# A change to a kernel

A Trainium2 kernel in raw Bass. Each change is traced through the code before it is run; then its result is given, and at the end why.

## The inputs

From the reference program:

~~~python
kernel_name = 'mk_recurrent_d1_jaxref_r8_e7a584'
_drawn_inputs = setup_inputs
def setup_inputs(seed: int=0):
    np.random.seed(seed)
    _w = jnp.asarray
    def _L0_attn_setup():
        import jax, jax.numpy as jnp
        import numpy as np
        DIM = 512
        N_HEADS = 32
        HEAD_DIM = DIM // N_HEADS
        key = jax.random.key(seed)
        k0, k1, k2, k3, k4 = jax.random.split(key, 5)
        B, T = (2, 256)
        x = jax.random.normal(k0, (B, T, DIM), dtype=jnp.float32)
        s = 1.0 / np.sqrt(DIM)
        wq = jax.random.normal(k1, (DIM, DIM), dtype=jnp.float32) * s
        wk = jax.random.normal(k2, (DIM, HEAD_DIM), dtype=jnp.float32) * s
        wv = jax.random.normal(k3, (DIM, HEAD_DIM), dtype=jnp.float32) * s
        wo = jax.random.normal(k4, (DIM, DIM), dtype=jnp.float32) * s
        return {'x': x, 'wq': wq, 'wk': wk, 'wv': wv, 'wo': wo}
    _L0_attn_in = _L0_attn_setup()
    def _L0_ffn_setup():
        import jax, jax.numpy as jnp
        import numpy as np
        THRESHOLD = 3.0
        def _ste_quant_rows(a):
            scale = jnp.max(jnp.abs(a), axis=-1, keepdims=True) / 127.0
            scale = jnp.maximum(scale, 1e-08)
            q = jnp.clip(jnp.round(a / scale), -127.0, 127.0) * scale
            return a + jax.lax.stop_gradient(q - a)
        def _linear8bit(x, W, b):
            col_max = jnp.max(jnp.abs(x), axis=tuple(range(x.ndim - 1)))
            outlier = col_max > THRESHOLD
            x_in = jnp.where(outlier, 0.0, x)
            x_out = jnp.where(outlier, x, 0.0)
            y = _ste_quant_rows(x_in) @ _ste_quant_rows(W).T
            y = y + x_out @ W.T + b
            return y
        key = jax.random.key(seed)
        k1, k2, k3, k4, k5 = jax.random.split(key, 5)
        dim1, dim2 = (512, 2048)
        x = jax.random.normal(k1, (4, 256, dim1), dtype=jnp.float32)
        W1 = jax.random.normal(k2, (dim2, dim1), dtype=jnp.float32) * 0.02
        b1 = jax.random.normal(k3, (dim2,), dtype=jnp.float32) * 0.01
        W2 = jax.random.normal(k4, (dim1, dim2), dtype=jnp.float32) * 0.02
        b2 = jax.random.normal(k5, (dim1,), dtype=jnp.float32) * 0.01
        return {'x': x, 'W1': W1, 'b1': b1, 'W2': W2, 'b2': b2}
    _L0_ffn_in = _L0_ffn_setup()
    _d = {'L0_attn_x': _L0_attn_in['x'], 'L0_attn_wq': _L0_attn_in['wq'], 'L0_attn_wk': _L0_attn_in['wk'], 'L0_attn_wv': _L0_attn_in['wv'], 'L0_attn_wo': _L0_attn_in['wo'], 'L0_ffn_W1': _L0_ffn_in['W1'], 'L0_ffn_b1': _L0_ffn_in['b1'], 'L0_ffn_W2': _L0_ffn_in['W2'], 'L0_ffn_b2': _L0_ffn_in['b2']}
    _x0 = _d['L0_attn_x']
    _d['L0_attn_x'] = jax.random.normal(jax.random.fold_in(jax.random.key(seed), 1), (4, 512, 512), dtype=_x0.dtype)
    del _x0
    return _d
def setup_inputs(seed=0):
    import zlib
    import numpy as np
    out = dict(_drawn_inputs(seed))
    spreads = {}
    factors = {'L0_ffn_b1': 64.0, 'L0_ffn_b2': 62.185}
    for name, (base, spread) in spreads.items():
        noise = np.random.default_rng([zlib.crc32(name.encode()), seed]).standard_normal(out[name].shape)
        drawn = base * np.exp(spread * noise) if base else spread * noise
        out[name] = jnp.asarray(drawn.astype(out[name].dtype))
    for name, factor in factors.items():
        out[name] = (out[name] * factor).astype(out[name].dtype)
    return out
~~~

## The kernel

This version passes the check below. Parts that the changes do not touch are left out, as marked.

~~~python
from contextlib import ExitStack
import concourse.bass as bass
from concourse import mybir
ALU = mybir.AluOpType
ACT = mybir.ActivationFunctionType
AX_X = mybir.AxisListType.X
F32 = mybir.dt.float32
F32R = mybir.dt.float32r
BF16 = mybir.dt.bfloat16
P = 128
BANK = 512
LN_EPS = 1e-5
THRESHOLD = 3.0
QMAX = 127.0
SCALE_MIN = 1e-8
MAGIC = 12582912.0
SPARE, RUN, STEP = 100, 5, 2.0 ** 25
def block_layernorm_attention_ffn(nc, x, wq, wk, wv, wo, W1, b1, W2, b2, out):
    B, T, D = x.shape
    HD = wk.shape[1]
    H = D // HD
    F = W1.shape[0]
    N = B * T
    KT = D // P
    NT = N // P
    QT = T // P
    FT = F // P
    HPF = P // HD
    U = B * KT
# ... lines 30 to 32 left out
    out_rows = out.rearrange("b t d -> (b t) d")
    xn_d = nc.dram_tensor("xn_scratch", (N, D), F32, kind="Internal").ap()
    xe_d = nc.dram_tensor("xe_scratch", (N, D), F32, kind="Internal").ap()
# ... lines 36 to 38 left out
    w2t_d = nc.dram_tensor("w2t_scratch", (FT, P, D), F32, kind="Internal").ap()
    with ExitStack() as whole:
        def sem(name):
            return whole.enter_context(nc.semaphore(name))
        def sb_in(ctx):
            return lambda name, shape, dt=F32: ctx.enter_context(nc.sbuf_tensor(name, shape, dt))
# ... lines 45 to 61 stand in the diff
        wol = sa("wol", [P, KT, D], F32R)
        km = sa("km", [P, B, 2, T], F32R)
        ks = sa("ks", [P, B, 2, T], F32R)
        vones = sa("vones", [P, B, QT, 2 * HD])
        stack = [sa("stack0", [P, NPAIR, T], F32R)]
        later_q = sa("later_q", [P, P])
        def fill_spare(i):
            spare = slice(6 * HD, P)
            return nc.gpsimd.tensor_copy(stack[i][spare, :, :].rearrange("r h (j k) -> r (h j) k", k=P),
                                         later_q[spare, :].rearrange("r (o k) -> r o k", o=1)
# ... lines 72 to 84 stand in the diff
        wo_in = xa[:, 0:KT, :]
        kvf, kvh, kvl = ob[:, 0, :], ob[:, 1, :], w1t_0[:, :]
        bnst = sp_("bnst", [P, NT, 6])
        mv = sp_("mv", [P, NT, 2])
        ve = sp_("ve", [P, NT])
        sd = sp_("sd", [P, NT])
        rstd = sp_("rstd", [P, NT])
        nt_ = sp_("newton", [P, NT])
# ... lines 93 to 152 left out
        with nc.Block() as block:
# ... lines 154 to 186 left out
            def _(pool):
# ... lines 188 to 192 left out
                nc.gpsimd.memset(wkvh[:, :, 6 * HD:7 * HD].bitcast(F32), 0.0).then_inc(s_wkvz, 1)
                nc.gpsimd.memset(wkvl[:, :, 6 * HD:7 * HD].bitcast(F32), 0.0).then_inc(s_wkvz, 1)
# ... lines 195 to 204 left out
                for n, lo, size, v in bands:
# ... lines 206 to 209 left out
                                                 fill=0.0, base=lo + size - 1, pattern=[[0, 1]],
                                                 channel_multiplier=-1))
# ... lines 212 to 218 stand in the diff
                    step(nc.gpsimd.memset(tile[:, :], 0.0))
# ... lines 220 to 229 left out
                for g in range(B):
# ... lines 231 to 233 left out
                    for p in range(2):
                        nc.gpsimd.tensor_tensor(ks[:, g, p, :], km[:, g, p, :].bitcast(F32),
                                                cols[:, 4 + p:5 + p].broadcast_to([P, T]), ALU.add).then_inc(s_ks, 1)
# ... lines 237 to 387 left out
            def _(pe):
# ... lines 389 to 402 left out
                for kind, g, k in a_order:
                    xh, xl = xth[g % 2], xtl[g % 2]
                    dst = bank((kind, g, k))
# ... lines 406 to 444 left out
                    if kind == "b1":
                        pe.wait_ge(s_wload["b1"], 16)
                        nc.tensor.transpose(dst[:, 0:FT], b1_in[:, :], ident[0:FT, 0:FT]).then_inc(s_pa, 1)
                    if kind == "magic":
                        pe.wait_ge(s_magc, 1)
                        for c in range(KT):
                            last = nc.tensor.matmul(dst[:, P * c:P * (c + 1)], ones_b[:, :], diag[:, c, :],
# ... lines 452 to 454 left out
        stack += [sa(f"stack{i}", [P, NPAIR, T], F32R) for i in (1, 2)]
        NP_ = NPAIR * sum(T - P * k for k in range(QT))
        probs = [sa(f"probs{p}", [P, NP_]) for p in range(2)]
# ... lines 458 to 470 stand in the diff
        w1_rec = sa("w1_rec", [P, 2])
        xs = sa("xs", [P, 3])
        MAXB, STB, PVB, MISCB = (0, 1, 2), (3, 4, 5), 6, 7
        NMAX, NST = len(MAXB), len(STB)
# ... lines 475 to 477 left out
        BANKS = [(0, 0, 1), (0, 1, 1), (0, 2, 1), (0, 3, 1), (1, 0, 1), (1, 1, 1), (1, 2, 1), (1, 3, 1),
                 (2, 0, 2), (2, 2, 2), (3, 0, 4)]
        NB = len(BANKS)
        KT_END = [4, 8, 10, 11]
        GROUPS = [(0, 1), (2, 3)]
        NG = len(GROUPS)
        s_sm = [sem(f"stack_maxima{i}") for i in range(3)]
# ... lines 485 to 488 left out
        s_exp = sem("exp_done")
        s_msk = sem("probs_masked")
        s_pv = sem("pv_done")
# ... lines 492 to 500 left out
        s_obs = [sem(f"projected_stored{i}") for i in range(2)]
        s_obt = sem("projected_tail_stored")
        s_xl = sem("xn_tile_loaded")
        s_xm = sem("x_inliers_ready")
# ... lines 505 to 507 left out
        s_xes = sem("x_quantized_stored")
# ... lines 509 to 511 left out
        s_tt = sem("tail_rows_transposed")
        s_w1n = [sem(f"w1_loaded{i}") for i in range(2)]
# ... lines 514 to 519 stand in the diff
        MAX_AT = 3
        STEPS = CH * (U + 3) + LAG
# ... lines 522 to 524 left out
        XLOAD_AT, XMASK_AT, XSCALE_AT, XROUND_AT, XBACK_AT, XSTORE_AT = -1, 15, 21, 25, 26, 30
# ... lines 526 to 535 left out
        def unit_at(g, at):
            t = g - CH - LAG - at
            return t // CH if t % CH == 0 and 0 <= t < CH * U else -1
        def maximized(g, after):
            t = g - after
            return t // CH - 1 if t > 0 and t % CH == 0 and t // CH <= U else -1
        def projected(g, after=0):
# ... lines 543 to 546 left out
                    return (b, *table[t])
            return (-1, -1, -1)
# ... lines 549 to 554 stand in the diff
        def tail_tile(g, after=0):
            i, r = divmod(g - after - CH * U - 1, TAIL_STEP)
            return i if r == 0 and 0 <= i < EARLY else -1
        misc = []
        for g in range(STEPS):
            if maximized(g, MAX_AT) >= 0:
                misc.append(("m", maximized(g, MAX_AT), 0))
# ... lines 562 to 567 left out
        def pv_count(u, p, group):
            return NG * (2 * u + p) + group + 1
# ... lines 570 to 573 left out
        with nc.Block() as block:
            def evict(act, b, j):
# ... lines 576 to 578 left out
                if i >= 2 and i not in TAIL_OUT:
                    act.wait_ge(s_obs[i % 2], 16 * min(i // 2, (NT - QT) // 2))
                nc.scalar.copy(projected_rows(i), ps[:, bank_of(("o", b, j)), :]).then_inc(s_ob, 1)
            def quantize_x(dve, i, part):
                if part == 0:
# ... lines 584 to 586 left out
                    nc.vector.tensor_reduce(xs[:, 0:1], xm[:, :], AX_X, ALU.max,
                                            apply_absolute_value=True).then_inc(s_xst, 1)
# ... lines 589 to 601 left out
            def _(sp):
                def queries(u):
                    if u >= 3:
                        sp.wait_ge(s_st, 2 * NB * (u - 2))
                    stack_queries(sp, u)
                def maxima(u):
# ... lines 608 to 610 left out
                    sp.dma_start(stack[u % 3][6 * HD:6 * HD + 4, :, :].bitcast(F32),
                                 mhl[:, :].bitcast(F32)).then_inc(s_sm[u % 3], 16)
                queries(1)
                queries(2)
                for g in range(STEPS):
# ... lines 616 to 620 left out
                    u = unit_at(g, XSTORE_AT)
                    if u >= 0:
                        sp.wait_ge(s_xe, u + 1)
                        sp.dma_start(xe_d[P * u:P * (u + 1), :], xm[:, :]).then_inc(s_xes, 16)
                    i = tail_tile(g, -5)
                    if i >= 0:
                        sp.wait_ge(s_xes, 16 * (i + 1))
# ... lines 628 to 636 stand in the diff
                    if maximized(g, MAX_AT + 2) >= 0:
                        maxima(maximized(g, MAX_AT + 2))
                    b, j, k = projected(g, 2)
                    if b >= 0 and k == KT - 1:
                        n = QT * b + j
                        sp.wait_ge(s_ob, n + 1)
# ... lines 643 to 649 stand in the diff
                    fill_spare(i).then_inc(s_z, 1)
                    pool.wait_ge(s_z, i + 1)
                for g in range(STEPS):
                    u = unit_at(g, XMASK_AT)
                    if u >= 0:
                        pool.wait_ge(s_xl, 16 * (u + 1))
                        if u:
                            pool.wait_ge(s_xes, 16 * u)
                        nc.gpsimd.tensor_tensor(xm[:, :], xi[:, :], inlier_row[:, :],
                                                ALU.mult).then_inc(s_xm, 1)
                    u = unit_at(g, XROUND_AT)
                    if u >= 0:
                        pool.wait_ge(s_xt, u + 1)
                        nc.gpsimd.tensor_tensor(xm[:, :], xm[:, :], magic_row[:, :],
                                                ALU.subtract).then_inc(s_xr, 1)
                    if unit_at(g, W1_ROUND_AT) == U - 1:
                        pool.wait_ge(s_w1m, 1)
                        nc.gpsimd.tensor_tensor(w1t_0[:, :], w1t_0[:, :], magic_row[:, :],
                                                ALU.subtract).then_inc(s_w1r, 1)
# ... lines 669 to 692 left out
            def _(act):
                for g in range(STEPS):
                    u, s_ = scored(g)
                    if 0 <= u < U and s_ < 2 * NB:
# ... lines 697 to 701 left out
                        if u:
                            act.wait_ge(s_pv, pv_count(u - 1, p, group_of(kt)))
                        o = P_OFF[kt] + h0 * w
                        nc.scalar.activation(probs[p][:, o:o + nh * w], ps[:, STB[n % NST], 0:nh * w],
                                             ACT.Exp).then_inc(s_exp, 1)
# ... lines 707 to 711 left out
                    u = unit_at(g, XBACK_AT)
# ... lines 713 to 715 left out
                    if maximized(g, MAX_AT + 1) >= 0:
                        u = maximized(g, MAX_AT + 1)
                        n = misc_at[("m", u, 0)]
                        act.wait_ge(s_mf, n + 1)
# ... lines 720 to 725 stand in the diff
                    i = tail_tile(g, 1)
                    if i >= 0:
                        act.wait_ge(s_tt, i + 1)
                        nc.scalar.copy(big_h[:, :, P * i:P * (i + 1)],
                                       ps[:, MAXB[i % NMAX], :].rearrange("p (k t) -> p k t", k=KT)).then_inc(s_xh, 1)
            @block.vector
            def _(dve):
# ... lines 733 to 738 left out
                def normalize(u, part):
                    if part == 0:
                        dve.wait_ge(s_pv, pv_count(u, 0, NG - 1))
# ... lines 742 to 745 left out
                    if part == 1:
                        dve.wait_ge(s_pv, pv_count(u, 1, NG - 1))
# ... lines 748 to 759 left out
                for g in range(STEPS):
                    if g < CH * U:
# ... lines 762 to 767 left out
                        if m == 3:
                            src = bank.rearrange("p (s a k) -> p s a k", s=2, a=2)
                            dst = mine[:, QT:QT + 2, :].rearrange("p s (a h) -> p s a h", a=2)[:, :, :, hp]
                        else:
# ... lines 772 to 774 left out
                            dst = mine[:, qt, :].rearrange("p (a h) -> p a h", a=2)[:, p0:p0 + npar, hp]
# ... lines 776 to 787 left out
                    if i >= 0:
                        dve.wait_ge(s_xh, i + 1)
                        nc.vector.tensor_tensor(big_l[:, :, P * i:P * (i + 1)],
                                                ps[:, MAXB[i % NMAX], :].rearrange("p (k t) -> p k t", k=KT),
                                                big_h[:, :, P * i:P * (i + 1)].bitcast(F32),
                                                ALU.subtract).then_inc(s_xlo, 1)
                    if unit_at(g, W1_SCALE_AT) == U - 1:
                        dve.wait_ge(s_w1n[0], 16)
                        nc.vector.tensor_reduce(w1_rec[:, 0:1], xi[:, :], AX_X, ALU.max,
                                                apply_absolute_value=True).then_inc(s_w1st, 1)
                        dve.wait_ge(s_w1st, 1)
                        nc.vector.tensor_scalar(w1_scale[:, 0:1], w1_rec[:, 0:1], 1.0 / QMAX, SCALE_MIN, ALU.mult,
                                                ALU.max).then_inc(s_w1st, 1)
                        dve.wait_ge(s_w1st, 2)
                        nc.vector.reciprocal(w1_rec[:, 1:2], w1_scale[:, 0:1]).then_inc(s_w1st, 1)
                        dve.wait_ge(s_w1st, 3)
# ... lines 804 to 809 stand in the diff
                        if u >= 2:
# ... lines 811 to 814 left out
                        nc.vector.tensor_tensor(row_hl[:, u % 2, :, 1, :], whole, high, ALU.subtract).then_inc(s_rl, 1)
            @block.tensor
            def _(pe):
                def max_piece(u, c):
# ... lines 819 to 827 left out
                    for qt, own, p0, npar in PIECES[m]:
# ... lines 829 to 831 left out
                        if m == 1:
                            dst = bank.rearrange("p (a k) -> p a k", a=2)[:, :, keys]
                        else:
                            dst = bank[:, o:o + npar * w].rearrange("p (a k) -> p a k", a=npar)
# ... lines 836 to 873 left out
                def project(b, j, k):
                    dst = ps[:, bank_of(("o", b, j)), :]
# ... lines 876 to 887 left out
                def maxima(u):
                    pe.wait_ge(s_rl, u + 1)
                    dst = misc_bank(("m", u, 0))
# ... lines 891 to 895 left out
                for g in range(STEPS):
# ... lines 897 to 909 left out
                    if i >= 0:
                        pe.wait_ge(s_tr[i % 2], 16 * (i // 2 + 1))
                        if i < NMAX:
                            pe.wait_ge(s_red, CH * U)
                        else:
                            pe.wait_ge(s_xlo, i - NMAX + 1)
                        for k in range(KT):
# ... lines 917 to 952 stand in the diff
        s_he = sem("h_evicted")
        s_hst = [sem(f"h_stored{i}") for i in range(2)]
        s_cm = sem("feature_max_step")
        s_c2 = sem("feature_magic_ready")
# ... lines 957 to 972 stand in the diff
        with nc.Block() as block:
# ... lines 974 to 978 left out
            def h_tile(f):
                return hs[f % 2][:, :] if f < SPILL else h_on[:, f - SPILL, :]
# ... lines 981 to 1002 stand in the diff
                    j, part = divmod(f, KT)
                    sp.wait_ge(s_w2ev, f + 1)
                    sp.dma_start(w2t_d[KT * part:KT * (part + 1), :, P * j:P * (j + 1)].rearrange("q p o -> p q o"),
                                 w2e[f % 2][:, :].rearrange("p (q o) -> p q o", q=KT)).then_inc(s_w2st_d[f % 2], 16)
                    if part == KT - 1 and j + 1 < KT:
                        sp.dma_start(w2n[:, :], W2[P * (j + 1):P * (j + 2), :]).then_inc(s_w2n, 16)
                    if f < SPILL:
                        sp.wait_ge(s_he, NC * (f + 1))
                        sp.dma_start(h_d[f, :, :], hs[f % 2][:, :]).then_inc(s_hst[f % 2], 16)
                for i in range(2):
                    sp.wait_ge(s_w2st_d[i], 16 * FT // 2)
                    sp.wait_ge(s_hst[i], 16 * ((SPILL + 1 - i) // 2))
            @block.gpsimd
            def _(pool):
                nc.gpsimd.memset(absmax[:, :], 0.0).then_inc(s_acc, 1)
                def round_w1(f):
                    pool.wait_ge(s_w1m, f + 1)
                    nc.gpsimd.tensor_tensor(w1t[f % 2][:, :], w1t[f % 2][:, :], magic_row[:, :],
                                            ALU.subtract).then_inc(s_w1r, 1)
# ... lines 1022 to 1025 left out
            def _(act):
                def high_w1(f):
                    n = aux_at[("w1", f)]
                    act.wait_ge(s_aux, n + 1)
                    if f >= 2:
                        act.wait_ge(s_hb, NC * (f - 1))
                    nc.scalar.copy(w1h[f % 2][:, :, :].rearrange("p k f -> p (k f)"),
                                   ps[:, 4 + n % 4, :]).then_inc(s_w1hi, 1)
                def high_x(i):
                    n = aux_at[("x", i)]
# ... lines 1036 to 1053 stand in the diff
                        nc.scalar.activation(h_tile(f)[:, BANK * c:BANK * (c + 1)], ps[:, c, :], ACT.Identity,
                                             bias=b1_col[:, f:f + 1], scale=w1_scale[:, f:f + 1]).then_inc(s_he, 1)
                        if c == (0 if f == FT - 1 else 1) and f:
                            abs_h(act, f - 1)
                        if c == 2 and f + 1 < FT:
                            high_w1(f + 1)
# ... lines 1060 to 1067 left out
            def _(dve):
                def scale_w1(f):
                    dve.wait_ge(s_w1n[f % 2], 16 * (f // 2 + 1))
                    nc.vector.tensor_reduce(cst[:, 0:1], w1n[f % 2][:, :], AX_X, ALU.max,
                                            apply_absolute_value=True).then_inc(s_w1st, 1)
                    dve.wait_ge(s_w1st, 3 * f + 1)
                    nc.vector.tensor_scalar(w1_scale[:, f:f + 1], cst[:, 0:1], 1.0 / QMAX, SCALE_MIN, ALU.mult,
                                            ALU.max).then_inc(s_w1st, 1)
# ... lines 1076 to 1082 stand in the diff
                def low_w1(f):
                    n = aux_at[("w1", f)]
                    dve.wait_ge(s_w1hi, f + 1)
                    nc.vector.tensor_tensor(w1l[f % 2][:, :, :].rearrange("p k f -> p (k f)"), ps[:, 4 + n % 4, :],
                                            w1h[f % 2][:, :, :].rearrange("p k f -> p (k f)").bitcast(F32),
                                            ALU.subtract).then_inc(s_w1lo, 1)
                def low_x(i):
                    n = aux_at[("x", i)]
                    dve.wait_ge(s_xh, i + 1)
                    nc.vector.tensor_tensor(big_l[:, :, P * i:P * (i + 1)],
                                            ps[:, 4 + n % 4, :].rearrange("p (k t) -> p k t", k=KT),
                                            big_h[:, :, P * i:P * (i + 1)].bitcast(F32),
# ... lines 1095 to 1107 stand in the diff
                    dve.wait_ge(s_he, NC * (f + 1))
                    nc.vector.tensor_reduce(inl2[:, f:f + 1], h_tile(f), AX_X, ALU.max,
                                            apply_absolute_value=True).then_inc(s_cm, 1)
                    dve.wait_ge(s_cm, f + 1)
                    nc.vector.tensor_scalar(magic2[:, f:f + 1], inl2[:, f:f + 1], THRESHOLD, MAGIC, ALU.is_le,
                                            ALU.mult).then_inc(s_c2, 1)
                    nc.vector.tensor_scalar(inl2[:, f:f + 1], inl2[:, f:f + 1], THRESHOLD, None,
                                            ALU.is_le).then_inc(s_c2, 1)
                def accumulate_max(f):
# ... lines 1117 to 1134 stand in the diff
                    if f:
                        accumulate_max(f - 1)
                f = FT - 1
                for c in range(NC):
                    dve.wait_ge(s_he, NC * f + c + 1)
                    nc.vector.tensor_reduce(cmax[:, c:c + 1], h_tile(f)[:, BANK * c:BANK * (c + 1)], AX_X,
                                            ALU.max, apply_absolute_value=True).then_inc(s_cm, 1)
                dve.wait_ge(s_cm, f + NC)
                nc.vector.tensor_reduce(inl2[:, f:f + 1], cmax[:, :], AX_X, ALU.max).then_inc(s_cm, 1)
                dve.wait_ge(s_cm, f + NC + 1)
                nc.vector.tensor_scalar(magic2[:, f:f + 1], inl2[:, f:f + 1], THRESHOLD, MAGIC, ALU.is_le,
                                        ALU.mult).then_inc(s_c2, 1)
# ... lines 1147 to 1155 left out
            def _(pe):
                def aux_bank(use):
                    n = aux_at[use]
                    if n >= 4:
                        kind, i = aux[n - 4]
                        pe.wait_ge({"x": s_xlo, "w1": s_w1lo, "w2": s_w2ev}[kind], i + 1)
# ... lines 1162 to 1170 stand in the diff
                    dst = aux_bank(("w1", f))
                    pe.wait_ge(s_w1r, f + 1)
                    for k in range(KT):
                        last = nc.tensor.transpose(dst[:, P * k:P * (k + 1)], w1t[f % 2][:, P * k:P * (k + 1)],
                                                   ident[:, :])
                    last.then_inc(s_aux, 1)
                def transpose_w2(f):
                    j, part = divmod(f, KT)
                    dst = aux_bank(("w2", f))
                    pe.wait_ge(s_w2s, j + 1)
                    for q in range(KT):
# ... lines 1182 to 1195 stand in the diff
                            pe.wait_ge(s_xlo, QT * (c + 1))
                        if f:
                            pe.wait_ge(s_he, NC * (f - 1) + c + 1)
                        t = slice(BANK * c, BANK * (c + 1))
                        dst = ps[:, c, :]
                        for k in range(KT):
                            nc.tensor.matmul(dst, w1h[f % 2][:, k, :], big_h[:, k, t], start=(k == 0), stop=False)
                            nc.tensor.matmul(dst, w1h[f % 2][:, k, :], big_l[:, k, t], start=False, stop=False)
# ... lines 1204 to 1206 left out
                for kind, i in aux[-4:]:
                    pe.wait_ge({"x": s_xlo, "w1": s_w1lo, "w2": s_w2ev}[kind], i + 1)
# ... lines 1209 to 1217 left out
        HALF = N // 2
# ... lines 1219 to 1236 left out
        HT = HALF // P
        ab4 = absmax[:, :].rearrange("p (i d) -> p i d", i=4)
        yb = [ab4[:, i, :] for i in range(4)] + [yb2[:, i, :] for i in range(4)]
# ... lines 1240 to 1263 left out
        s_sol = [sem(f"attended_loaded{i}") for i in range(LB)]
# ... lines 1265 to 1271 stand in the diff
            if i < HT:
                return sob[i % LB][:, :], xb[i % LB][:, :]
            return h_on[:, i - HT, 0:D], h_on[:, i - HT, D:2 * D]
        def round_multiplied(engine, m):
            hf, kk = divmod(m, FT)
            if kk == FT - 1:
                engine.wait_ge(s_sum, HT * (hf + 1))
            else:
                engine.wait_ge(s_mm, (FT - 1) * hf + kk + 1)
        with nc.Block() as block:
            @block.sync
            def _(sp):
# ... lines 1284 to 1294 left out
                def load_last(i):
                    if LB <= i < HT:
                        sp.wait_ge(s_z, i - LB + 1)
                    if i == HT:
                        sp.wait_ge(s_q1, FT + ON)
                    loaded = s_sol[i % LB] if i < HT else s_late[i - HT]
                    so_to, x_to = partners(i)
                    sp.dma_start(so_to, so_d[P * i:P * (i + 1), :]).then_inc(loaded, 16)
# ... lines 1303 to 1309 stand in the diff
                load_h(1)
                sp.dma_start(b2_row[:, :], b2.rearrange("(o n) -> o n", o=1).broadcast_to([P, D])).then_inc(s_b2, 16)
                for i in range(2):
                    sp.wait_ge(s_obs[i], 16 * (NT // 2 - 1))
                for i in range(LB):
                    load_last(i)
                for m in range(M2):
# ... lines 1317 to 1321 left out
                    if 0 <= i < HT:
                        store(i)
                        if i + LB < HT:
                            load_last(i + LB)
                    if FT + ON <= m:
                        for i in range(HT + (m - FT - ON) * HT // SPILL, HT + (m - FT - ON + 1) * HT // SPILL):
# ... lines 1328 to 1335 stand in the diff
                def bias(i):
                    pool.wait_ge(s_y1, i + 1)
                    nc.gpsimd.tensor_tensor(yb[i % HT], yb[i % HT], b2_row[:, :], ALU.add).then_inc(s_y2, 1)
                def residual(i):
                    pool.wait_ge(s_gz, i + 1)
                    nc.gpsimd.tensor_tensor(yb[i % HT], yb[i % HT], partners(i)[1],
# ... lines 1342 to 1350 left out
            def _(act):
                def silu(i):
# ... lines 1353 to 1357 left out
                    nc.scalar.activation(yb[i % HT], yb[i % HT], ACT.Silu).then_inc(s_g, 1)
# ... lines 1359 to 1380 left out
            def _(dve):
# ... lines 1382 to 1398 left out
                def quantize_h(m):
# ... lines 1400 to 1410 left out
                    nc.vector.tensor_tensor(hq[m % 2][:, :], src, rec_row[:, t], ALU.mult).then_inc(s_q1, 1)
                    dve.wait_ge(s_q1, m + 1)
                    nc.vector.tensor_scalar(hq[m % 2][:, :], hq[m % 2][:, :], magic2[:, f:f + 1],
                                            magic2[:, f:f + 1], ALU.add, ALU.subtract).then_inc(s_q2, 1)
                def low_w2(m):
                    dve.wait_ge(s_v3, m + 1)
                    nc.vector.tensor_tensor(w2l[m % RB], w2f[m % 2], w2h[m % RB].bitcast(F32),
                                            ALU.subtract).then_inc(s_v4, 1)
                def low_h(m):
                    dve.wait_ge(s_q3, m + 1)
                    nc.vector.tensor_tensor(hql[m % RB], hq[m % 2][:, :], hqh[m % RB].bitcast(F32),
                                            ALU.subtract).then_inc(s_q4, 1)
                def take(i):
                    if i == 0:
# ... lines 1425 to 1431 stand in the diff
                def add_bias(i):
                    dve.wait_ge(s_y1, i + 1)
                    nc.vector.tensor_tensor(yb[i % HT], yb[i % HT], b2_row[:, :], ALU.add).then_inc(s_y3, 1)
                def gate(i):
                    dve.wait_ge(s_g, i + 1)
                    if i < HT:
                        dve.wait_ge(s_sol[i % LB], 32 * (i // LB + 1))
                    else:
                        dve.wait_ge(s_late[i - HT], 32)
                    nc.vector.tensor_tensor(yb[i % HT], yb[i % HT], partners(i)[0],
                                            ALU.mult).then_inc(s_gz, 1)
# ... lines 1443 to 1445 left out
                dve.wait_ge(s_rr, NC // 2)
# ... lines 1447 to 1449 left out
                dve.wait_ge(s_rr, NC)
# ... lines 1451 to 1519 left out
def kernel(**inputs):
# ... lines 1521 to 1526 left out
    for name in _INS:
        a = _np.ascontiguousarray(inputs[name])
        arrays[f"in_{name}_dram"] = a
        args.append(nc.dram_tensor(f"in_{name}_dram", a.shape, _mybir.dt.from_np(a.dtype), kind="ExternalInput").ap())
    for i, (shape, dtype) in enumerate(_OUTS):
        dt = _mybir.dt.from_np(_np.dtype(dtype))
        args.append(nc.dram_tensor(f"out_{i}_dram", shape, dt, kind="ExternalOutput").ap())
# ... lines 1534 to 1537 left out
~~~

## The check

Each version is built for the chip and then run in the instruction-level simulator with its race detector on. The run must end, and the outputs must be finite and agree with the reference within bounds. A version can fail by a data race, a semaphore race, a deadlock, NaN or inf, wrong values, a read of memory that it has not written, or a refusal by the build. The simulator fills memory that was never written with NaN and refuses most reads of bytes that still belong to an earlier tile. The race detector takes semaphore waits and drains, with what follows from them, as order. Queue order serves between TensorE's matmuls and transposes, except in the row-tile case below; on another engine it does not order a compute instruction's write after an earlier compute instruction's read, whatever the distance. It also counts as data races, when nothing orders them, two engines on one PSUM bank and 32-partition quadrant, reads included; two matmuls from different row tiles of one tiling mode into one bank and quadrant; and two Pool instructions in which different Q7 cores both read or both write the same 16 partitions, the cores being counted from each operand's start partition. A wait on an engine's compute instruction covers its earlier compute instructions. Most reads of SBUF or PSUM bytes last written under another tensor's name are refused, padding included.

## Change 1, to the kernel above

~~~diff
--- before.py
+++ after.py
@@ -45,17 +45,19 @@
         sb = sb_in(whole)
         ps = whole.enter_context(nc.psum_tensor("ps", [P, 8, BANK], F32))
         ident = sb("ident", [P, P])
-        ident_b = sb("ident_b", [P, P], BF16)
-        ones_b = sb("ones_b", [P, P], BF16)
-        ones_f = sb("ones_f", [P, P])
         magic_row = sb("magic_row", [P, D])
         inlier_row = sb("inlier_row", [P, D])
         b1_col = sb("b1_col", [P, FT])
         big_h = sb("big_h", [P, KT, N], F32R)
         big_l = sb("big_l", [P, KT, N], F32R)
         w1_scale = sb("w1_scale", [P, FT])
+        w2_scale = sb("w2_scale", [P, KT])
+        cst = sb("cst", [P, 4])
         ob = sb("projected_rows", [P, 2, D])
         w1t_0 = sb("w1t_first", [P, D])
+        w1h_0 = sb("w1_high_first", [P, KT, P], F32R)
+        w1l_0 = sb("w1_low_first", [P, KT, P], F32R)
+        flat = [w[:, :, :].rearrange("p k f -> p (k f)") for w in (w1h_0, w1l_0)]
         attn_ctx = ExitStack()
         sa = sb_in(attn_ctx)
         woh = sa("woh", [P, KT, D], F32R)
@@ -72,13 +74,14 @@
                                          .broadcast_to([P - 6 * HD, NPAIR * QT, P]))
         prep = ExitStack()
         sp_ = sb_in(prep)
+        ident_b = sp_("ident_b", [P, P], BF16)
+        ones_b = sp_("ones_b", [P, P], BF16)
         xa = sp_("xa", [P, 2 * QT, D])
         wk_in = sp_("wk_in", [P, KT, HD])
         wv_in = sp_("wv_in", [P, KT, HD])
         wqh = sp_("wqh", [P, KT, D], F32R)
         wql = sp_("wql", [P, KT, D], F32R)
-        wkvh = sp_("wkvh", [P, KT, P], F32R)
-        wkvl = sp_("wkvl", [P, KT, P], F32R)
+        wkvh, wkvl = w1h_0, w1l_0
         xth = [sp_(f"xth{i}", [P, KT, BANK], F32R) for i in range(2)]
         xtl = [sp_(f"xtl{i}", [P, KT, BANK], F32R) for i in range(2)]
         wq_in = [ob[:, 0, :], ob[:, 1, :], w1t_0[:, :], magic_row[:, :]]
@@ -212,7 +215,6 @@
                     step(nc.gpsimd.tensor_tensor(cols[:, n:n + 1], cols[:, n:n + 1], band[:, :], ALU.add))
                 nc.gpsimd.memset(vones[:, :, :, :], 1.0).then_inc(s_const, 1)
                 nc.gpsimd.memset(ones_b[:, :], 1.0)
-                nc.gpsimd.memset(ones_f[:, :], 1.0)
                 pool.wait_ge(s_const, 1)
                 nc.gpsimd.tensor_copy(ident_b[:, :], ident[:, :]).then_inc(s_const, 1)
                 def steps_along(tile, values):
@@ -458,13 +460,13 @@
         P_OFF = [NPAIR * sum(T - P * j for j in range(k)) for k in range(QT)]
         rowmax = sa("rowmax", [P, 2, QT + 2, HPF])
         row_hl = sa("row_hl", [P, 2, QT, 2, HPF])
-        mhl = sa("mhl", [2 * HPF, T], F32R)
         ta = sa("ta", [P, T // 32, 32])
         tb = sa("tb", [P, T // 32, 32])
         rec = sa("rec", [P, 2, T // 32])
         def attended(part, u):
             b, f = divmod(u, KT)
             return part[:, f, T * b:T * (b + 1)]
+        mhl = flat[1][0:2 * HPF, :]
         xi = sa("xi", [P, D])
         xm = sa("xm", [P, D])
         tail_rows = sa("tail_rows", [P, 2, D])
@@ -514,6 +516,12 @@
         s_w1st = sem("w1_scale_step")
         s_w1m = sem("w1_scaled")
         s_w1r = sem("w1_rounded")
+        s_w2p = sem("first_w2_loaded")
+        s_w2st = sem("w2_scale_step")
+        s_xel = [sem(f"xe_loaded{i}") for i in range(QT)]
+        s_w1t = sem("first_w1_transposed")
+        s_w1hi = sem("w1_high")
+        s_w1lo = sem("w1_low")
         s_xh = sem("xe_high")
         s_xlo = sem("xe_low")
         LAG = 11
@@ -549,6 +557,8 @@
         EARLY = NT - QT
         TAIL_STEP = 2
         W1_LOAD_AT, W1_SCALE_AT, W1_ROUND_AT = 21, 30, 31
+        W2_LOAD_AT, W2_SCALE_AT = 28, 38
+        W1_TURN_AT, W1_HIGH_AT, W1_LOW_AT = 36, 37, 37
         TAIL_OUT = (NT - QT, NT - QT + 1)
         def projected_rows(i):
             return tail_rows[:, i % 2, :] if i in TAIL_OUT else ob[:, i % 2, :]
@@ -628,9 +638,16 @@
                         if i >= 2:
                             sp.wait_ge(s_tt, i - 1)
                         sp.dma_start(tail_rows[:, i % 2, :], xe_d[P * i:P * (i + 1), :]).then_inc(s_tr[i % 2], 16)
+                    if unit_at(g, XSTORE_AT + 1) == U - 1:
+                        sp.wait_ge(s_xm, NT)
+                        sp.wait_ge(s_xes, 16 * (EARLY + 1))
+                        sp.dma_start(inlier_row[:, :], xe_d[P * EARLY:P * (EARLY + 1), :]).then_inc(s_xel[0], 16)
                     if unit_at(g, W1_LOAD_AT) == U - 1:
                         sp.wait_ge(s_xt, NT)
                         sp.dma_start(xi[:, :], W1[0:P, :]).then_inc(s_w1n[0], 16)
+                    if unit_at(g, W2_LOAD_AT) == U - 1:
+                        sp.wait_ge(s_pv, pv_count(U - 1, 0, NG - 1))
+                        sp.dma_start(probs[0][:, 0:F], W2[0:P, :]).then_inc(s_w2p, 16)
                     u = unit_at(g, 2 * NB + 1)
                     if 0 <= u < U - 3:
                         queries(u + 3)
@@ -643,7 +660,6 @@
                         sp.dma_start(so_d[P * n:P * (n + 1), :], projected_rows(n)
                                      ).then_inc(s_obt if n in TAIL_OUT else s_obs[n % 2], 16)
                 sp.wait_ge(s_xes, 16 * NT)
-                sp.wait_ge(s_obt, 16 * len(TAIL_OUT))
             @block.gpsimd
             def _(pool):
                 for i in (1, 2):
@@ -720,6 +736,9 @@
                         if u:
                             act.wait_ge(s_sm[(u - 1) % 3], 16 * ((u - 1) // 3 + 1))
                         nc.scalar.copy(mhl[:, :], ps[0:2 * HPF, MISCB, :]).then_inc(s_mh, 1)
+                    if unit_at(g, W1_HIGH_AT) == U - 1:
+                        act.wait_ge(s_w1t, 1)
+                        nc.scalar.copy(flat[0], ps[:, STB[0], :]).then_inc(s_w1hi, 1)
                     b, j, k = projected(g, 1)
                     if b >= 0 and k == KT - 1:
                         evict(act, b, j)
@@ -804,6 +823,20 @@
                         nc.vector.scalar_tensor_tensor(out=w1t_0[:, :], in0=xi[:, :], scalar=w1_rec[:, 1:2],
                                                        in1=magic_row[:, :], op0=ALU.mult,
                                                        op1=ALU.add).then_inc(s_w1m, 1)
+                    if unit_at(g, W2_SCALE_AT) == U - 1:
+                        dve.wait_ge(s_w2p, 16)
+                        nc.vector.tensor_reduce(cst[:, 2:3], probs[0][:, 0:F], AX_X, ALU.max,
+                                                apply_absolute_value=True).then_inc(s_w2st, 1)
+                        dve.wait_ge(s_w2st, 1)
+                        nc.vector.tensor_scalar(w2_scale[:, 0:1], cst[:, 2:3], 1.0 / QMAX, SCALE_MIN, ALU.mult,
+                                                ALU.max).then_inc(s_w2st, 1)
+                        dve.wait_ge(s_w2st, 2)
+                        nc.vector.reciprocal(cst[:, 3:4], w2_scale[:, 0:1]).then_inc(s_w2st, 1)
+                    if unit_at(g, W1_LOW_AT) == U - 1:
+                        dve.wait_ge(s_w1hi, 1)
+                        dve.wait_ge(s_sm[(U - 1) % 3], 16 * ((U - 1) // 3 + 1))
+                        nc.vector.tensor_tensor(flat[1], ps[:, STB[0], :], flat[0].bitcast(F32),
+                                                ALU.subtract).then_inc(s_w1lo, 1)
                     if maximized(g, 0) >= 0:
                         u = maximized(g, 0)
                         whole, high = rowmax[:, u % 2, 0:QT, :], row_hl[:, u % 2, :, 0, :]
@@ -917,36 +950,37 @@
                             last = nc.tensor.transpose(ps[:, MAXB[i % NMAX], P * k:P * (k + 1)],
                                                        tail_rows[:, i % 2, P * k:P * (k + 1)], ident[:, :])
                         last.then_inc(s_tt, 1)
+                    if unit_at(g, W1_TURN_AT) == U - 1:
+                        pe.wait_ge(s_w1r, 1)
+                        pe.wait_ge(s_exp, 2 * NB * U)
+                        for k in range(KT):
+                            last = nc.tensor.transpose(ps[:, STB[0], P * k:P * (k + 1)], w1t_0[:, P * k:P * (k + 1)],
+                                                       ident[:, :])
+                        last.then_inc(s_w1t, 1)
         attn_ctx.close()
         ffn = ExitStack()
         sf = sb_in(ffn)
         ON = FT - SPILL
         h_on = sf("h_on", [P, ON, N])
         absmax = sf("absmax", [P, N])
-        w2_scale = sf("w2_scale", [P, KT])
         magic2 = sf("magic2", [P, FT])
         one = ExitStack()
         s1 = sb_in(one)
         NC = N // BANK
-        xe = [ob[:, i, :] for i in range(2)]
         w1n = [s1(f"w1n{i}", [P, D]) for i in range(2)]
         w1t = [w1t_0, s1("w1t_second", [P, D])]
-        w1h = [s1(f"w1h{i}", [P, KT, P], F32R) for i in range(2)]
-        w1l = [s1(f"w1l{i}", [P, KT, P], F32R) for i in range(2)]
+        w1h = [w1h_0, s1("w1_high_second", [P, KT, P], F32R)]
+        w1l = [w1l_0, s1("w1_low_second", [P, KT, P], F32R)]
         w2n = s1("w2n", [P, F])
         w2e = [s1(f"w2e{i}", [P, D]) for i in range(2)]
         hs = [s1(f"hs{i}", [P, N]) for i in range(2)]
+        xe = [inlier_row[:, :]] + [hs[1][:, D * i:D * (i + 1)] for i in range(3)]
         habs = s1("habs", [P, N])
-        cst = s1("cst", [P, 4])
         inl2 = s1("inl2", [P, FT])
         cmax = s1("cmax", [P, NC])
-        s_xel = [sem(f"xe_loaded{i}") for i in range(2)]
         s_w2n = sem("w2_loaded")
-        s_w2st = sem("w2_scale_step")
         s_w2s = sem("w2_scaled")
         s_aux = sem("aux_full")
-        s_w1hi = sem("w1_high")
-        s_w1lo = sem("w1_low")
         s_w2ev = sem("w2_evicted")
         s_w2st_d = [sem(f"w2_stored{i}") for i in range(2)]
         s_hb = sem("h_full")
@@ -957,16 +991,16 @@
         s_ab = sem("h_abs_ready")
         s_acc = sem("absmax_step")
         s_t2 = sem("absmax_transposed")
-        def w2_chunk(f):
-            return 1 if f else NC - 1
+        def w2_group(f, c):
+            return {(1, 1): 0, (1, NC - 1): 1}.get((f, c), f if f > 1 and c == 1 else -1)
         def late_x(f, c):
             return range(EARLY + 2 * c - 2, EARLY + 2 * c) if f == 0 and c in (1, 2) else ()
-        aux = [("w1", 0)]
+        aux = []
         for f in range(FT):
             for c in range(NC):
                 aux += [("x", i) for i in late_x(f, c)]
-                if c == w2_chunk(f):
-                    aux.append(("w2", f))
+                if w2_group(f, c) >= 0:
+                    aux.append(("w2", w2_group(f, c)))
                 if c == 2 and f + 1 < FT:
                     aux.append(("w1", f + 1))
         aux_at = {use: n for n, use in enumerate(aux)}
@@ -981,22 +1015,17 @@
             @block.sync
             def _(sp):
                 def load_x(i):
-                    if i < EARLY + 2:
-                        sp.wait_ge(s_obs[(i - EARLY) % 2], 16 * (NT // 2 - 1))
-                    else:
-                        sp.wait_ge(s_aux, aux_at[("x", i - 2)] + 1)
-                    sp.dma_start(xe[(i - EARLY) % 2], xe_d[P * i:P * (i + 1), :]).then_inc(s_xel[(i - EARLY) % 2], 16)
+                    sp.dma_start(xe[i - EARLY], xe_d[P * i:P * (i + 1), :]).then_inc(s_xel[i - EARLY], 16)
                 def load_w1(f):
                     if f >= 2:
                         sp.wait_ge(s_w1m, f - 1)
                     sp.dma_start(w1n[f % 2][:, :], W1[P * f:P * (f + 1), :]).then_inc(s_w1n[f % 2], 16)
-                load_x(EARLY)
                 load_x(EARLY + 1)
                 load_w1(1)
+                for i in range(EARLY + 2, NT):
+                    load_x(i)
                 load_w1(2)
                 sp.dma_start(w2n[:, :], W2[0:P, :]).then_inc(s_w2n, 16)
-                for i in range(EARLY + 2, NT):
-                    load_x(i)
                 for f in range(FT):
                     if f + 3 < FT:
                         load_w1(f + 3)
@@ -1036,18 +1065,20 @@
                     act.wait_ge(s_aux, n + 1)
                     nc.scalar.copy(big_h[:, :, P * i:P * (i + 1)],
                                    ps[:, 4 + n % 4, :].rearrange("p (k t) -> p k t", k=KT)).then_inc(s_xh, 1)
-                high_w1(0)
                 for f in range(FT):
                     for c in range(NC):
                         for i in late_x(f, c):
                             high_x(i)
-                        if c == w2_chunk(f):
-                            n = aux_at[("w2", f)]
+                        q = w2_group(f, c)
+                        if q >= 0:
+                            n = aux_at[("w2", q)]
                             act.wait_ge(s_aux, n + 1)
-                            if f >= 2:
-                                act.wait_ge(s_w2st_d[f % 2], 16 * (f // 2))
-                            nc.scalar.copy(w2e[f % 2][:, :], ps[:, 4 + n % 4, :]).then_inc(s_w2ev, 1)
+                            if q >= 2:
+                                act.wait_ge(s_w2st_d[q % 2], 16 * (q // 2))
+                            nc.scalar.copy(w2e[q % 2][:, :], ps[:, 4 + n % 4, :]).then_inc(s_w2ev, 1)
                         act.wait_ge(s_hb, NC * f + c + 1)
+                        if c == 0 and f == 1:
+                            act.wait_ge(s_obt, 16 * len(TAIL_OUT))
                         if c == 0 and 2 <= f < SPILL:
                             act.wait_ge(s_hst[f % 2], 16 * (f // 2))
                             act.wait_ge(s_cm, f - 1)
@@ -1076,7 +1107,9 @@
                     dve.wait_ge(s_w1st, 3 * f + 2)
                     nc.vector.reciprocal(cst[:, 1:2], w1_scale[:, f:f + 1]).then_inc(s_w1st, 1)
                     dve.wait_ge(s_w1st, 3 * f + 3)
-                    if f >= 2:
+                    if f == 2:
+                        dve.wait_ge(s_w1t, 1)
+                    if f > 2:
                         dve.wait_ge(s_aux, aux_at[("w1", f - 2)] + 1)
                     nc.vector.scalar_tensor_tensor(out=w1t[f % 2][:, :], in0=w1n[f % 2][:, :], scalar=cst[:, 1:2],
                                                    in1=magic_row[:, :], op0=ALU.mult, op1=ALU.add).then_inc(s_w1m, 1)
@@ -1095,13 +1128,14 @@
                                             ALU.subtract).then_inc(s_xlo, 1)
                 def scale_w2(j):
                     dve.wait_ge(s_w2n, 16 * (j + 1))
-                    nc.vector.tensor_reduce(cst[:, 2:3], w2n[:, :], AX_X, ALU.max,
-                                            apply_absolute_value=True).then_inc(s_w2st, 1)
-                    dve.wait_ge(s_w2st, 3 * j + 1)
-                    nc.vector.tensor_scalar(w2_scale[:, j:j + 1], cst[:, 2:3], 1.0 / QMAX, SCALE_MIN, ALU.mult,
-                                            ALU.max).then_inc(s_w2st, 1)
-                    dve.wait_ge(s_w2st, 3 * j + 2)
-                    nc.vector.reciprocal(cst[:, 3:4], w2_scale[:, j:j + 1]).then_inc(s_w2st, 1)
+                    if j:
+                        nc.vector.tensor_reduce(cst[:, 2:3], w2n[:, :], AX_X, ALU.max,
+                                                apply_absolute_value=True).then_inc(s_w2st, 1)
+                        dve.wait_ge(s_w2st, 3 * j + 1)
+                        nc.vector.tensor_scalar(w2_scale[:, j:j + 1], cst[:, 2:3], 1.0 / QMAX, SCALE_MIN, ALU.mult,
+                                                ALU.max).then_inc(s_w2st, 1)
+                        dve.wait_ge(s_w2st, 3 * j + 2)
+                        nc.vector.reciprocal(cst[:, 3:4], w2_scale[:, j:j + 1]).then_inc(s_w2st, 1)
                     dve.wait_ge(s_w2st, 3 * j + 3)
                     nc.vector.tensor_scalar(w2n[:, :], w2n[:, :], cst[:, 3:4], None, ALU.mult).then_inc(s_w2s, 1)
                 def feature_max(f):
@@ -1117,18 +1151,18 @@
                     dve.wait_ge(s_ab, f + 1)
                     dve.wait_ge(s_acc, f + 1)
                     nc.vector.tensor_tensor(absmax[:, :], absmax[:, :], habs[:, :], ALU.max).then_inc(s_acc, 1)
-                low_w1(0)
                 scale_w1(1)
-                scale_w2(0)
                 for f in range(FT):
                     if f == 0:
                         for i in range(EARLY, NT):
                             low_x(i)
+                        low_w1(1)
+                        scale_w2(0)
                     if f:
                         feature_max(f - 1)
                     if f + 2 < FT:
                         scale_w1(f + 2)
-                    if f + 1 < FT:
+                    if 0 < f < FT - 1:
                         low_w1(f + 1)
                     if f % KT == KT - 1 and f + 1 < FT:
                         scale_w2((f + 1) // KT)
@@ -1162,9 +1196,9 @@
                     return ps[:, 4 + n % 4, :]
                 def transpose_x(i):
                     dst = aux_bank(("x", i))
-                    pe.wait_ge(s_xel[(i - EARLY) % 2], 16 * ((i - EARLY) // 2 + 1))
+                    pe.wait_ge(s_xel[i - EARLY], 16)
                     for k in range(KT):
-                        last = nc.tensor.transpose(dst[:, P * k:P * (k + 1)], xe[(i - EARLY) % 2][:, P * k:P * (k + 1)],
+                        last = nc.tensor.transpose(dst[:, P * k:P * (k + 1)], xe[i - EARLY][:, P * k:P * (k + 1)],
                                                    ident[:, :])
                     last.then_inc(s_aux, 1)
                 def transpose_w1(f):
@@ -1182,14 +1216,13 @@
                         c = P * (KT * part + q)
                         last = nc.tensor.transpose(dst[:, P * q:P * (q + 1)], w2n[:, c:c + P], ident[:, :])
                     last.then_inc(s_aux, 1)
-                transpose_w1(0)
                 for f in range(FT):
                     pe.wait_ge(s_w1lo, f + 1)
                     for c in range(NC):
                         for i in late_x(f, c):
                             transpose_x(i)
-                        if c == w2_chunk(f):
-                            transpose_w2(f)
+                        if w2_group(f, c) >= 0:
+                            transpose_w2(w2_group(f, c))
                         if c == 2 and f + 1 < FT:
                             transpose_w1(f + 1)
                         if f == 0:
@@ -1265,7 +1298,7 @@
         s_late = [sem(f"late_rows_loaded{i}") for i in range(HT)]
         s_gz = sem("gated")
         s_z = sem("residual_added")
-        s_out = [sem(f"out_stored{i}") for i in range(HT)]
+        s_out = [sem(f"out_stored{i}") for i in range(HT // 2)]
         BIAS_BY_DVE = (HT + 1, HT + 3, HT + 5, HT + 6, HT + 7)
         TOGETHER, AHEAD = 3, 1
         def partners(i):
@@ -1303,7 +1336,7 @@
                     sp.dma_start(x_to, x_rows[P * i:P * (i + 1), :]).then_inc(loaded, 16)
                 def store(i):
                     sp.wait_ge(s_z, i + 1)
-                    sp.dma_start(out_rows[P * i:P * (i + 1), :], yb[i % HT]).then_inc(s_out[i % HT], 16)
+                    sp.dma_start(out_rows[P * i:P * (i + 1), :], yb[i % HT]).then_inc(s_out[i % (HT // 2)], 16)
                 load_w2(0)
                 load_w2(1)
                 load_h(0)
@@ -1328,8 +1361,8 @@
                             load_last(i)
                 for i in range(HT, NT):
                     store(i)
-                for i in range(HT):
-                    sp.wait_ge(s_out[i], 16 * NT // HT)
+                for i in range(HT // 2):
+                    sp.wait_ge(s_out[i], 32 * NT // HT)
             @block.gpsimd
             def _(pool):
                 pool.wait_ge(s_b2, 16)
@@ -1425,7 +1458,7 @@
                         dve.wait_ge(s_rr, NC + 1)
                     dve.wait_ge(s_sum, i + 1)
                     if i >= HT:
-                        dve.wait_ge(s_out[i % HT], 16)
+                        dve.wait_ge(s_out[i % (HT // 2)], 32)
                     nc.vector.scalar_tensor_tensor(out=yb[i % HT], in0=ps[:, i % HT, :],
                                                    scalar=h_scale[:, i:i + 1], in1=w2_row[:, :],
                                                    op0=ALU.mult, op1=ALU.mult).then_inc(s_y1, 1)
~~~

### Trace

1. Hunks in order.
- Whole-kernel SBUF: `ones_f` dropped; `w2_scale`, `cst`, `w1h_0`, `w1l_0`, `flat` added.
- `ident_b`, `ones_b` move into `prep`; `wkvh, wkvl` become `w1h_0, w1l_0`; the `ones_f` memset goes.
- `mhl` becomes rows 0:16 of `flat[1]`.
- New or moved semaphores: `s_w2p`, `s_w2st`, `s_xel` (4), `s_w1t`, `s_w1hi`, `s_w1lo`; new step constants.
- SP in attention: load of xe tile 12 into `inlier_row`, load of W2 into `probs[0]`; the closing `s_obt` wait goes.
- ACT, DVE and PE in attention: first W1 tile transposed into bank 3, evicted, split; W2 scale computed.
- FFN buffers: `xe` over `inlier_row` and `hs[1]`; aux order changed, `w2_group` added, several waits changed; ACT takes the `s_obt` wait at f=1, c=0.
- Tail: `s_out` halves to 4 semaphores.

2. Constants: B=4, T=512, D=512, HD=16, F=2048, N=2048, KT=4, NT=16, QT=4, FT=16, HPF=8, U=16, NC=4, EARLY=12. `TAIL_OUT` is (12, 13).

3. Does `flat[1]` meet `mhl` traffic? DVE writes it after `s_sm[0]` ≥ 16·6=96. Units 0,3,...,15 give six DMAs, so the last read of `mhl` has landed. ACT's last copy comes before that DMA. Closed by `dve.wait_ge(s_sm[(U - 1) % 3], ...)`.

4. Is bank 3 free for the W1 transpose? PE waits `s_exp` ≥ 2·11·16=352, every exponential. ACT reads after `s_w1t`, DVE after `s_w1hi`, so no two engines share the bank at once. The transpose reads `w1t_0` after `s_w1r` ≥ 1. Closed.

5. Is `inlier_row` still read when SP overwrites it? The printed reader is Pool's mask, and `s_xm` ≥ 16 covers all of it. Tile 12 in DRAM: `s_xes` ≥ 208 is thirteen stores. Pool waits for store u-1 before it rewrites `xm`, so stores do not overlap and the count is exact. Closed.

6. `probs[0]` holds 5120 floats and takes 2048. The wait is `pv_count(15, 0, 1)` = 2·30+1+1 = 62, so the p=0 products of the last unit are done. DVE then takes `s_w2st` to 1, 2, 3; `scale_w2(0)` later waits 3. `cst` columns 2:4 are not touched by the W1 scale, which uses 0:2. Closed.

7. FFN aux: n=0..3 are x12..x15, n=4 is w1(1), n=5 w2(0), n=6 w1(2), n=7 w2(1), n=8 w2(2). For n=4, PE waits `s_xlo` ≥ 13, given by `low_x(12)`. DVE then runs `low_w1(1)`, needing `s_w1hi` 2 from ACT at f=0, c=2, before `scale_w2(0)`; PE asks for `s_w2s` only at f=1. No cycle. SP at f=0 waits `s_w2ev` 1, given by ACT at f=1; ACT needs `s_hst[0]` only at f=2. Middle trip f=3: w2 group 3 is evicted, SP refills `w2n`, DVE scales it. Closed.

8. `xe[1..3]` lie in `hs[1]` bytes 0 to 6143. ACT first writes `hs[1]` at f=1, c=0 after `s_hb` ≥ 5, a PE matmul behind all the x transposes. Each load has its own `s_xel`. Closed.

9. `s_out`: take(8) waits `s_out[0]` ≥ 32, stores 0 and 4. Store 8 cannot fill it, as it follows take(8). The last value is four stores, 64 = 32·16/8. Closed.

10. What guarded `tail_rows` after the attention block? Stores 12 and 13 read it and increment `s_obt`. The wait `sp.wait_ge(s_obt, 16 * len(TAIL_OUT))` is gone from the block's end; the only new one is ACT's, at f=1, c=0. The Trainium skill's DMA page gives only the completion semaphore as order. So which new tensors lie over `tail_rows`?

11. Offsets from the start of the `sa` region, with NPAIR=4 (eight heads in two halves): woh 0, wol 8192, km 16384, ks 32768, vones 49152, stack0 51200, later_q 59392, stack1 59904, stack2 68096, probs 76288 and 96768, rowmax 117248, row_hl 117632, ta 118144, tb 120192, rec 122240, xi 122368, xm 124416, tail_rows 126464 to 130560. Row buffer 1, used by tile 13, is 128512 to 130560.

12. FFN from the same start: h_on takes 8192·ON, absmax 8192, magic2 64, w1n 4096, w1t, w1h and w1l second 6144, w2n 8192, w2e 4096, hs 16384, habs 8192, inl2 64, cmax 16. After h_on, hs[1] starts at 38976, habs at 47168, inl2 at 55360. The whole-kernel part is 80544 bytes. The attention total is 80544+130580=211124, under about 208 KiB.

13. SPILL is on left-out lines. `h_on[:, i - HT, ...]` for i to 15 needs ON ≥ 8, and the space, about 208 KiB less 80544 and 55440, about 76,800, allows ON ≤ 9. With ON=8 the FFN ends at 120976, below `tail_rows`, and nothing overlaps. With ON=9, habs is 120896 to 129088, inl2 129088 to 129152, cmax to 129168: habs, inl2 and cmax lie over `tail_rows`. The formula `(SPILL + 1 - i) // 2` handles an odd SPILL, and an `s_obt` wait just before the first `abs_h` fits habs lying there. Both lean towards ON=9, SPILL=7, without proving it.

14. With ON=9, follow each write. habs: first written by `abs_h(act, 0)` at f=1, c=1, behind ACT's `s_obt` wait, so safe. cmax: written at f=15, behind later `s_he`. inl2: DVE at f=1 runs `feature_max(0)`, whose wait is `s_he` ≥ NC·1=4. Those four increments come from ACT at f=0, all before its `s_obt` wait. DVE's earlier waits, `s_xh`, `s_w1hi`, `s_w1n` and `s_w2n` among them, do not name `s_obt` either. `nc.vector.tensor_reduce(inl2[:, f:f + 1], ...)` then writes 129088 to 129092, inside row buffer 1, which the store of tile 13 reads. No printed wait on `s_obt` orders that DMA's read before this write.

15. Could block exit order it? The FFN's later `sp.wait_ge(s_obs[i], ...)` and the moved `s_obt` wait both treat stores as outliving the block. In practice the store has long finished, but the detector needs order.

16. Moved `ident_b` and `ones_b`, and dropped `ones_f`: no printed line uses them after prep. The remaining uses are left out and carry no verdict.

17. The only likely fault found is the pair of tile 13's store reading `tail_rows` and DVE writing `inl2`, with no wait on `s_obt` found between them. It needs ON to be 9, which the space sum and the placement of ACT's wait favour. Forecast: a data race. With ON=8, the riskiest new access would be the `hs[1]` loads, closed by `s_hb` ≥ 5.

Verdict before the run: it fails with a data race (chance of passing: 36 in 100).

### Result

The version passed the check. It also gave the right result on a Trainium2 chip.

## Why change 1 passed

A near version deadlocked:

~~~text
DeadlockException: Deadlock detected!
simulate(): machine quiescent with 41 timeline(s) still parked — deadlock:
  core 0 I-7173: parked on SemWait { wait: SyncWait { sync_type: semaphore, id: 199, ant_name: Some("w2_evicted"), wait_mode: sem_ge_imm, wait_value: Some(1), wait_reg: None }, receive_overhead_ns: 0 }
  core 0 I-7255: parked on SemWait { wait: SyncWait { sync_type: semaphore, id: 183, ant_name: Some("w1_scaled"), wait_mode: sem_ge_imm, wait_value: Some(3), wait_reg: None }, receive_overhead_ns: 35 }
[cut]
~~~

From that version to this one:

~~~diff
--- before.py
+++ after.py
@@ -1197,7 +1197,7 @@
                 def transpose_x(i):
                     dst = aux_bank(("x", i))
-                    pe.wait_ge(s_xel[(i - EARLY) % 2], 16 * ((i - EARLY) // 2 + 1))
+                    pe.wait_ge(s_xel[i - EARLY], 16)
                     for k in range(KT):
-                        last = nc.tensor.transpose(dst[:, P * k:P * (k + 1)], xe[(i - EARLY) % 2][:, P * k:P * (k + 1)],
+                        last = nc.tensor.transpose(dst[:, P * k:P * (k + 1)], xe[i - EARLY][:, P * k:P * (k + 1)],
                                                    ident[:, :])
                     last.then_inc(s_aux, 1)
@@ -1299,5 +1299,5 @@
         s_gz = sem("gated")
         s_z = sem("residual_added")
-        s_out = [sem(f"out_stored{i}") for i in range(HT)]
+        s_out = [sem(f"out_stored{i}") for i in range(HT // 2)]
         BIAS_BY_DVE = (HT + 1, HT + 3, HT + 5, HT + 6, HT + 7)
         TOGETHER, AHEAD = 3, 1
@@ -1337,5 +1337,5 @@
                 def store(i):
                     sp.wait_ge(s_z, i + 1)
-                    sp.dma_start(out_rows[P * i:P * (i + 1), :], yb[i % HT]).then_inc(s_out[i % HT], 16)
+                    sp.dma_start(out_rows[P * i:P * (i + 1), :], yb[i % HT]).then_inc(s_out[i % (HT // 2)], 16)
                 load_w2(0)
                 load_w2(1)
@@ -1362,6 +1362,6 @@
                 for i in range(HT, NT):
                     store(i)
-                for i in range(HT):
-                    sp.wait_ge(s_out[i], 16 * NT // HT)
+                for i in range(HT // 2):
+                    sp.wait_ge(s_out[i], 32 * NT // HT)
             @block.gpsimd
             def _(pool):
@@ -1459,5 +1459,5 @@
                     dve.wait_ge(s_sum, i + 1)
                     if i >= HT:
-                        dve.wait_ge(s_out[i % HT], 16)
+                        dve.wait_ge(s_out[i % (HT // 2)], 32)
                     nc.vector.scalar_tensor_tensor(out=yb[i % HT], in0=ps[:, i % HT, :],
                                                    scalar=h_scale[:, i:i + 1], in1=w2_row[:, :],
~~~

The easiest place to break is the handoff of the last four x tiles. SP loads tile 12 during attention with `.then_inc(s_xel[0], 16)`, then tiles 13 to 15 with `.then_inc(s_xel[i - EARLY], 16)`. Each of four semaphores therefore ends at 16. The passing PE waits `pe.wait_ge(s_xel[i - EARLY], 16)` and reads `xe[i - EARLY]`.

The near version kept the two-slot wait. For i=14 it asks `s_xel[0]` for 16·(2//2+1)=32, and tile 12's load is its only increment. PE parks at f=0, c=2. The message fits this. DVE likely stops in `low_x(14)`, so `scale_w1(2)` never gives the third `w1_scaled`. ACT never reaches w2 group 0 at f=1, so SP waits for `w2_evicted` ≥ 1. The printed part of the message names these waits, not the PE one; the link is by code. The old index would also have read `xe[0]` for tile 14; not run.

The rule is from the code: a wait must not ask for more than the increments its semaphore receives. The buffers are safe too. After the x loads, `hs[1]` is next written by ACT after `s_hb` ≥ 5, which follows the x transposes. The `s_out` edit does not bear on the deadlock. Its wait of 32 takes both stores 0 and 4, so the shared semaphore names no partial completion.

The trace in hindsight. The forecast was wrong. Step 17 went wrong: step 14 had looked only for waits on `s_obt`. The sum allowed 8 as well as 9, and step 12's layout puts nothing over `tail_rows` at ON=8. `SPILL` is not printed, so a race resting on it was no printed fact. The pass shows no such race was reported; whether ON=8 or some other order explains that is not shown. Step 15's claim that "the store has long finished" had no line behind it either.

Step 8 reached the right place but too briefly: "Each load has its own `s_xel`" never quotes the PE wait or counts 16 for tiles 12 to 15. Step 7's "No cycle" also skips tile 14. Those counts, with `s_hb` ≥ 5, were the printed evidence for a pass. The sums of steps 3, 6, 9, 11 and 12 hold.

To carry over. When a two-slot DMA buffer becomes one buffer and one semaphore per tile, check that the consumer's wait index, wait value and buffer index all changed with the producer, and run the third tile by hand. An overlap that depends on an unprinted size should not carry the forecast.
